# Conditional residual kernel: transpose look-ahead cut from four pairs to three, start-up PSUM slots and load order rearranged, PE warm-up matmuls added

A Trainium2 kernel in raw Bass, reviewed for correctness before it was run.

## The reference

~~~python
import numpy as np
import jax
import jax.numpy as jnp
def _softmax(x, axis=-1):
    return jax.nn.softmax(x, axis=axis)
def _gelu(x):
    return jax.nn.gelu(x, approximate=True)
def _silu(x):
    return jax.nn.silu(x)
def _sigmoid(x):
    return jax.nn.sigmoid(x)
def _layernorm(x, axis=-1, eps=1e-05):
    m = jnp.mean(x, axis=axis, keepdims=True)
    v = jnp.var(x, axis=axis, keepdims=True)
    return (x - m) / jnp.sqrt(v + eps)
def _scatter_add(tgt, idx, src, axis=0):
    return tgt.at[idx].add(src)
def _segment_sum(src, seg, n):
    return jax.ops.segment_sum(src, seg, n)
kernel_name = 'mk_cond_resid_d1_seqx_r4_7cbe75'
def setup_inputs(seed: int=0):
    np.random.seed(seed)
    _w = jnp.asarray
    def _rec_inputs():
        import jax
        import jax.numpy as jnp
        _rk = jax.random.key(seed)
        x = 7.22e-05 + 1 * jax.random.normal(jax.random.fold_in(_rk, 1), (32, 256, 256), jnp.float32)
        _lenS = 256 - jax.random.randint(jax.random.fold_in(_rk, 7), (32,), 0, max(1, 256 // 4) + 1, jnp.int32)
        _lenS2 = 256 - jax.random.randint(jax.random.fold_in(_rk, 8), (32,), 0, max(1, 256 // 4) + 1, jnp.int32)
        cond_8 = jax.random.uniform(jax.random.fold_in(_rk, 11), (32, 8), jnp.float32, 0.0, 0.999837)
        return (x, cond_8)
    x, cond_8 = _rec_inputs()
    def _L0_cond_setup():
        import jax, jax.numpy as jnp
        import numpy as np
        key = jax.random.key(seed)
        k1, k2, k3, k4, k5 = jax.random.split(key, 5)
        B, N, T, O, G = (32, 64, 256, 256, 8)
        x = jax.random.normal(k1, (B, N, T), dtype=jnp.float32)
        y = jax.random.uniform(k2, (B, G), dtype=jnp.float32)
        weight = jax.random.normal(k3, (G, O, T), dtype=jnp.float32) * (1.0 / np.sqrt(T))
        mask = jax.random.uniform(k4, (O, T), dtype=jnp.float32)
        bias = jax.random.normal(k5, (O,), dtype=jnp.float32)
        return {'x': x, 'y': y, 'weight': weight, 'mask': mask, 'bias': bias}
    _L0_cond_all = _L0_cond_setup()
    _L0_cond_in = {k: v for k, v in _L0_cond_all.items() if k in ('weight', 'mask', 'bias')}
    del _L0_cond_all
    return {'x': x, 'cond_8': cond_8, 'L0_cond_weight': _L0_cond_in['weight'], 'L0_cond_mask': _L0_cond_in['mask'], 'L0_cond_bias': _L0_cond_in['bias']}
def reference(x, cond_8, L0_cond_weight, L0_cond_mask, L0_cond_bias):
    import jax
    import jax.numpy as jnp
    def _L0_cond_ref(x, y, weight, mask, bias):
        import jax, jax.numpy as jnp
        import numpy as np
        masked_w = weight * mask[None, :, :]
        w_bot = jnp.einsum('bg,got->bot', y, masked_w)
        return jnp.einsum('bnt,bot->bno', x, w_bot) + bias
    x = x + _L0_cond_ref(x, cond_8, L0_cond_weight, L0_cond_mask, L0_cond_bias)
    return x
_drawn_inputs = setup_inputs
def setup_inputs(seed=0):
    import zlib
    import numpy as np
    out = dict(_drawn_inputs(seed))
    spreads = {}
    factors = {}
    for name, (base, spread) in spreads.items():
        noise = np.random.default_rng([zlib.crc32(name.encode()), seed]).standard_normal(out[name].shape)
        drawn = base * np.exp(spread * noise) if base else spread * noise
        out[name] = jnp.asarray(drawn.astype(out[name].dtype))
    for name, factor in factors.items():
        out[name] = (out[name] * factor).astype(out[name].dtype)
    return out
~~~

## The kernel before

This version passed the check below.

~~~python
from contextlib import ExitStack
import concourse.bass as bass
from concourse import mybir
P = 128
F32 = mybir.dt.float32
F32R = mybir.dt.float32r
ALU = mybir.AluOpType
ACT = mybir.ActivationFunctionType
AX_X = mybir.AxisListType.X
BANK = 512
XS = 4
CH = 2
def conditional_residual(nc, x, cond, weight, mask, bias, out):
    B, N, T = x.shape
    G, O, _ = weight.shape
    R = P // G
    Q = O // R
    KC = T // P
    J = N // P
    PAIRS = B // 2
    CHUNKS = Q // CH
    GEN = CHUNKS * KC
    LOADS = 16 * 2 * (CHUNKS // XS)
    PAIR = 2 * J * T
    assert O == N == T and B * R == BANK and CH * BANK == PAIR == KC * BANK and J * O == BANK
    assert PAIRS % XS == 0 and CHUNKS % XS == 0
    x_dram = x.rearrange("(i b) (p j) t -> i p b (j t)", b=2, j=J)
    out_dram = out.rearrange("(i b) (p j) o -> i p b (j o)", b=2, j=J)
    weight_dram = weight.rearrange("g (r q) t -> r g (q t)", q=Q)
    mask_dram = mask.rearrange("(r q) t -> r (q t)", q=Q)
    with ExitStack() as ctx:
        def sb(name, shape, dt=F32):
            return ctx.enter_context(nc.sbuf_tensor(name, shape, dt))
        def psum(name, shape):
            return ctx.enter_context(nc.psum_tensor(name, shape, F32))
        def sem(name):
            return ctx.enter_context(nc.semaphore(name))
        w_hi = sb("w_hi", [P, KC, B, Q, R], F32R)
        w_lo = sb("w_lo", [P, KC, B, Q, R], F32R)
        mw_hi = sb("mw_hi", [P, 2, CH, T], F32R)
        mw_lo = sb("mw_lo", [P, 2, CH, T], F32R)
        y_hi = sb("y_hi", [P, B, R], F32R)
        y_lo = sb("y_lo", [P, B, R], F32R)
        x_ring = sb("x_ring", [P, XS, PAIR])
        out_ring = sb("out_ring", [P, XS, PAIR])
        xt_hi = sb("xt_hi", [P, XS, KC, 2, J, P], F32R)
        xt_lo = sb("xt_lo", [P, XS, KC, 2, J, P], F32R)
        bias_rows = sb("bias_rows", [P, O])
        ident = sb("ident", [P, P])
        cond_rows = sb("cond_rows", [B, G])
        cond_wide = sb("cond_wide", [B, R, G])
        diag = sb("diag", [P, R])
        yt_hi = sb("yt_hi", [P, B], F32R)
        yt_lo = sb("yt_lo", [P, B])
        slots = psum("slots", [P, 4, PAIR])
        def transposes(pair):
            return slots[:, 2 * (pair % 2) + 1, :]
        def first_transposes(pair):
            return slots[:, 2 * (pair % 2), :]
        def products(pair):
            return slots[:, 2 * (pair % 2), :]
        def weighed(c, k):
            return slots[:, 2 * k + (c + 1) % 2, :]
        yt_psum = weighed(0, 1)[:, 0:B]
        cond_loaded = sem("cond_loaded")
        bias_loaded = sem("bias_loaded")
        ident_zeroed = sem("ident_zeroed")
        ident_ready = sem("ident_ready")
        cond_widened = sem("cond_widened")
        yt_ready = sem("yt_ready")
        yt_hi_ready = sem("yt_hi_ready")
        y_parts_ready = sem("y_parts_ready")
        y_ready = sem("y_ready")
        slot_moved = [sem(f"slot_moved{s}") for s in range(XS)]
        masked = sem("masked")
        mw_hi_ready = sem("mw_hi_ready")
        mw_lo_ready = sem("mw_lo_ready")
        x_loaded = [sem(f"x_loaded{s}") for s in range(XS)]
        transposed = sem("transposed")
        xt_hi_ready = sem("xt_hi_ready")
        xt_lo_ready = sem("xt_lo_ready")
        x_biased = sem("x_biased")
        products_ready = sem("products_ready")
        half_ready = sem("half_ready")
        half_done = sem("half_done")
        w_hi_ready = sem("w_hi_ready")
        evacuated = sem("evacuated")
        block = ctx.enter_context(nc.Block())
        def stage(slot):
            whole = out_ring[:, slot, :].rearrange("p (w f) -> p w f", w=2)
            return whole[:, 0, :], whole[:, 1, :]
        def mask_chunk(engine, queue, c):
            raw, masks = stage(c % XS)
            queue.wait_ge(slot_moved[c % XS], 16 * 2 * (c // XS + 1))
            engine.tensor_tensor(raw, raw, masks, ALU.mult).then_inc(masked, 1)
        def low_chunk(engine, queue, c):
            raw, _ = stage(c % XS)
            queue.wait_ge(mw_hi_ready, c + 1)
            if c >= 2:
                queue.wait_ge(products_ready, KC * (c - 1))
            engine.tensor_tensor(mw_lo[:, c % 2].rearrange("p q t -> p (q t)"), raw,
                                 mw_hi[:, c % 2].rearrange("p q t -> p (q t)").bitcast(F32),
                                 ALU.subtract).then_inc(mw_lo_ready, 1)
        @block.sync
        def _(sp):
            def load_chunk(c):
                raw, masks = stage(c % XS)
                if c >= XS:
                    sp.wait_ge(mw_lo_ready, c - XS + 1)
                cols = slice(c * CH * T, (c + 1) * CH * T)
                sp.dma_start(raw, weight_dram[:, :, cols]).then_inc(slot_moved[c % XS], 16)
                sp.dma_start(masks, mask_dram[:, cols].unsqueeze(1).broadcast_to([R, G, CH * T])
                             ).then_inc(slot_moved[c % XS], 16)
            def load_pair(i, slot):
                sp.dma_start(x_ring[:, slot, :].rearrange("p (b f) -> p b f", b=2),
                             x_dram[i]).then_inc(x_loaded[slot], 16)
            sp.dma_start(cond_rows[:], cond).then_inc(cond_loaded, 16)
            load_chunk(0)
            load_pair(0, 0)
            load_chunk(1)
            load_pair(1, 1)
            load_chunk(2)
            sp.dma_start(bias_rows[:], bias.rearrange("(a o) -> a o", a=1).broadcast_to([P, O])).then_inc(bias_loaded, 16)
            load_chunk(3)
            for c in range(XS, CHUNKS):
                load_chunk(c)
            load_pair(2, 2)
            load_pair(3, 3)
            with sp.Fori(0, PAIRS // XS - 1) as r:
                for s in range(XS):
                    sp.wait_ge(x_biased, r * XS + s + 1)
                    load_pair((r + 1) * XS + s, s)
            for s in range(XS):
                sp.wait_ge(slot_moved[s], LOADS + 16 * (PAIRS // XS + (s == XS - 1)))
        @block.gpsimd
        def _(pool):
            nc.gpsimd.memset(ident[:], 0.0).then_inc(ident_zeroed, 1)
            pool.wait_ge(ident_zeroed, 1)
            nc.gpsimd.affine_select(out=ident[:], in_=ident[:], compare_op=ALU.not_equal, fill=1.0, base=0,
                                    pattern=[[-1, P]], channel_multiplier=1).then_inc(ident_ready, 1)
            pool.wait_ge(masked, 2)
            mask_chunk(nc.gpsimd, pool, 2)
            pool.wait_ge(mw_lo_ready, 2)
            for c in range(2, CHUNKS):
                low_chunk(nc.gpsimd, pool, c)
                if c == 2:
                    mask_chunk(nc.gpsimd, pool, 3)
                if c + 2 < CHUNKS:
                    mask_chunk(nc.gpsimd, pool, c + 2)
            pool.wait_ge(bias_loaded, 16)
            def add_bias(r, s):
                pool.wait_ge(transposed, r * XS + s + 1)
                pool.wait_ge(slot_moved[s], LOADS + 16 * r)
                rows, biased = (ring[:, s, :].rearrange("p (a o) -> p a o", o=O) for ring in (x_ring, out_ring))
                nc.gpsimd.tensor_tensor(biased, rows, bias_rows[:].unsqueeze(1).broadcast_to([P, 2 * J, O]),
                                        ALU.add).then_inc(x_biased, 1)
            with pool.Fori(0, PAIRS // XS) as r:
                for s in range(XS):
                    add_bias(r, s)
        @block.tensor
        def _(pe):
            def transpose_pair(s, whole, landed):
                pe.wait_ge(x_loaded[s], landed)
                for k in range(KC):
                    for b in range(2):
                        for j in range(J):
                            src = x_ring[:, s, :].rearrange("p (b j t) -> p b j t", b=2, j=J)
                            dst = whole.rearrange("p (k b j n) -> p k b j n", k=KC, b=2, j=J)
                            last = nc.tensor.transpose(dst[:, k, b, j, :], src[:, b, j, k * P:(k + 1) * P], ident[:])
                last.then_inc(transposed, 1)
            def weigh_chunk(c):
                pe.wait_ge(mw_hi_ready, c + 1)
                pe.wait_ge(mw_lo_ready, c + 1)
                for k in range(KC):
                    if c == 1:
                        pe.wait_ge(xt_lo_ready, k + 1)
                    if c >= 2:
                        pe.wait_ge(evacuated, KC * (c - 2) + k + 1)
                    for q in range(CH):
                        high = mw_hi[:, c % 2, q, k * P:(k + 1) * P]
                        low = mw_lo[:, c % 2, q, k * P:(k + 1) * P]
                        dst = weighed(c, k)[:, q * BANK:(q + 1) * BANK]
                        ym, yl = (y[:].rearrange("p b r -> p (b r)") for y in (y_hi, y_lo))
                        nc.tensor.matmul(dst, high, ym, start=True, stop=False)
                        nc.tensor.matmul(dst, high, yl, start=False, stop=False)
                        last = nc.tensor.matmul(dst, low, ym, start=False, stop=True)
                    last.then_inc(products_ready, 1)
            def multiply_pair(i, s):
                pe.wait_ge(xt_lo_ready, i + 1)
                pe.wait_ge(evacuated, GEN + i - 1)
                for b in range(2):
                    for j in range(J):
                        dst = products(s)[:, (b * J + j) * O:(b * J + j + 1) * O]
                        for k in range(KC):
                            high, low = xt_hi[:, s, k, b, j, :], xt_lo[:, s, k, b, j, :]
                            wh, wl = (w[:, k, 2 * i + b].rearrange("p q r -> p (q r)") for w in (w_hi, w_lo))
                            nc.tensor.matmul(dst, high, wh, start=(k == 0), stop=False)
                            nc.tensor.matmul(dst, high, wl, start=False, stop=False)
                            last = nc.tensor.matmul(dst, low, wh, start=False, stop=(k == KC - 1))
                    if b == 0 and isinstance(i, int) and i == PAIRS - 1:
                        last.then_inc(half_ready, 1)
                last.then_inc(products_ready, 1)
            pe.wait_ge(ident_ready, 1)
            pe.wait_ge(cond_widened, 1)
            nc.tensor.transpose(yt_psum, cond_wide[:].rearrange("b r g -> b (r g)"),
                                ident[0:B, 0:B]).then_inc(yt_ready, 1)
            pe.wait_ge(y_ready, 2)
            transpose_pair(0, first_transposes(0), 16)
            weigh_chunk(0)
            transpose_pair(1, first_transposes(1), 16)
            for c in range(1, CHUNKS):
                weigh_chunk(c)
            for i in (2, 3):
                pe.wait_ge(evacuated, KC * (CHUNKS - 2) + i - 1)
                transpose_pair(i, transposes(i), 16)
            pe.wait_ge(evacuated, GEN)
            with pe.Fori(0, PAIRS // XS - 1) as r:
                for s in range(XS):
                    i = r * XS + s
                    multiply_pair(i, s)
                    pe.wait_ge(xt_lo_ready, i + XS - 1)
                    transpose_pair(s, transposes(s), 16 * (r + 2))
            for i in range(PAIRS - XS, PAIRS):
                multiply_pair(i, i % XS)
        @block.scalar
        def _(act):
            act.wait_ge(yt_ready, 1)
            nc.scalar.copy(yt_hi[:], yt_psum).then_inc(yt_hi_ready, 1)
            def high_chunk(c):
                raw, _ = stage(c % XS)
                act.wait_ge(masked, c + 1)
                if c >= 2:
                    act.wait_ge(products_ready, KC * (c - 1))
                nc.scalar.copy(mw_hi[:, c % 2].rearrange("p q t -> p (q t)"), raw).then_inc(mw_hi_ready, 1)
            def high_weights(c):
                for k in range(KC):
                    if k == 1 and c + 2 < CHUNKS:
                        high_chunk(c + 2)
                    act.wait_ge(products_ready, KC * c + k + 1)
                    nc.scalar.copy(w_hi[:, k, :, CH * c:CH * (c + 1), :].rearrange("p b q r -> p q b r"),
                                   weighed(c, k).rearrange("p (q b r) -> p q b r", q=CH, r=R)
                                   ).then_inc(w_hi_ready, 1)
            def high_pair(i, s, whole):
                act.wait_ge(transposed, i + 1)
                nc.scalar.copy(xt_hi[:, s].rearrange("p k b j n -> p (k b j n)"), whole).then_inc(xt_hi_ready, 1)
            def store_pair(i, s):
                act.wait_ge(evacuated, GEN + i + 1)
                act.dma_start(out_dram[i], out_ring[:, s, :].rearrange("p (b f) -> p b f", b=2)).then_inc(slot_moved[s], 16)
            high_chunk(0)
            high_pair(0, 0, first_transposes(0))
            high_chunk(1)
            for c in range(CHUNKS):
                high_weights(c)
                if c == 0:
                    high_pair(1, 1, first_transposes(1))
            for i in (2, 3):
                high_pair(i, i, transposes(i))
            with act.Fori(0, PAIRS // XS - 1) as r:
                for s in range(XS):
                    i = (r + 1) * XS + s
                    act.wait_ge(products_ready, GEN + i - XS + 1)
                    high_pair(i, s, transposes(s))
                    store_pair(i - XS, s)
            for i in range(PAIRS - XS, PAIRS - 1):
                store_pair(i, i % XS)
            for b, (done, count) in enumerate(((half_done, 1), (evacuated, GEN + PAIRS))):
                act.wait_ge(done, count)
                act.dma_start(out_dram[PAIRS - 1, :, b, :], out_ring[:, XS - 1, b * J * O:(b + 1) * J * O]
                              ).then_inc(slot_moved[XS - 1], 16)
        @block.vector
        def _(dve):
            dve.wait_ge(cond_loaded, 16)
            nc.vector.tensor_copy(cond_wide[:], cond_rows[:].unsqueeze(1).broadcast_to([B, R, G])).then_inc(cond_widened, 1)
            dve.wait_ge(ident_ready, 1)
            nc.vector.tensor_reduce(diag[:], ident[:].rearrange("p (r g) -> p r g", r=R), axis=AX_X,
                                    op=ALU.add).then_inc(y_parts_ready, 1)
            dve.wait_ge(yt_hi_ready, 1)
            nc.vector.tensor_tensor(yt_lo[:], yt_psum, yt_hi[:].bitcast(F32),
                                    ALU.subtract).then_inc(y_parts_ready, 1)
            dve.wait_ge(y_parts_ready, 2)
            for y, yt in ((y_hi, yt_hi[:].bitcast(F32)), (y_lo, yt_lo[:])):
                nc.vector.tensor_tensor(y[:], yt.unsqueeze(2).broadcast_to([P, B, R]),
                                        diag[:].unsqueeze(1).broadcast_to([P, B, R]), ALU.mult).then_inc(y_ready, 1)
            mask_chunk(nc.vector, dve, 0)
            low_chunk(nc.vector, dve, 0)
            mask_chunk(nc.vector, dve, 1)
            def low_weights(c):
                for k in range(KC):
                    dve.wait_ge(w_hi_ready, KC * c + k + 1)
                    high, low = (w[:, k, :, CH * c:CH * (c + 1), :].rearrange("p b q r -> p q b r") for w in (w_hi, w_lo))
                    nc.vector.tensor_tensor(low, weighed(c, k).rearrange("p (q b r) -> p q b r", q=CH, r=R),
                                            high.bitcast(F32), ALU.subtract).then_inc(evacuated, 1)
            def low_pair(i, s, whole):
                dve.wait_ge(xt_hi_ready, i + 1)
                high, low = (xt[:, s].rearrange("p k b j n -> p (k b j n)") for xt in (xt_hi, xt_lo))
                nc.vector.tensor_tensor(low, whole, high.bitcast(F32),
                                        ALU.subtract).then_inc(xt_lo_ready, 1)
            def finish(s, batches, done):
                cols = slice(batches.start * J * O, batches.stop * J * O)
                result = out_ring[:, s, cols].rearrange("p (a r q) -> p a r q", r=R, q=Q)
                nc.vector.tensor_tensor(result, products(s)[:, cols].rearrange("p (a q r) -> p a r q", r=R, q=Q),
                                        result, ALU.add).then_inc(done, 1)
            def finish_pair(i, s):
                dve.wait_ge(products_ready, GEN + i + 1)
                dve.wait_ge(x_biased, i + 1)
                finish(s, range(0, 2), evacuated)
            low_pair(0, 0, first_transposes(0))
            low_chunk(nc.vector, dve, 1)
            for c in range(CHUNKS):
                low_weights(c)
                if c == 0:
                    low_pair(1, 1, first_transposes(1))
            for i in (2, 3):
                low_pair(i, i, transposes(i))
            with dve.Fori(0, PAIRS // XS - 1) as r:
                for s in range(XS):
                    i = r * XS + s
                    finish_pair(i, s)
                    low_pair(i + XS, s, transposes(s))
            for i in range(PAIRS - XS, PAIRS - 1):
                finish_pair(i, i % XS)
            dve.wait_ge(x_biased, PAIRS)
            dve.wait_ge(half_ready, 1)
            finish(XS - 1, range(0, 1), half_done)
            dve.wait_ge(products_ready, GEN + PAIRS)
            finish(XS - 1, range(1, 2), evacuated)
_INS = ["x", "cond_8", "L0_cond_weight", "L0_cond_mask", "L0_cond_bias"]
def kernel(**inputs):
    import numpy as np
    import concourse.bacc as bacc
    from concourse.bass_utils import run_bass_kernel_spmd
    nc = bacc.Bacc("TRN2", target_bir_lowering=False, num_devices=1)
    arrays, args = {}, []
    for name in _INS:
        a = np.ascontiguousarray(inputs[name])
        arrays[f"in_{name}"] = a
        args.append(nc.dram_tensor(f"in_{name}", a.shape, mybir.dt.from_np(a.dtype), kind="ExternalInput").ap())
    shape = inputs["x"].shape
    out = nc.dram_tensor("out", shape, F32, kind="ExternalOutput").ap()
    conditional_residual(nc, *args, out)
    result = run_bass_kernel_spmd(nc, [arrays], core_ids=[0])
    return result.results[0]["out"]
~~~

## The change

The change takes the transpose of pair 1 out of the weight-generation phase, so only pair 0 is transposed early, into PSUM slot 2, and the weight chunks get the load queue first. In the steady loop the transposes now run three pairs ahead of the products instead of four, so an `xt` ring slot was released one pair before it is refilled and ScalarE need not wait for the current pair's product. A short run of identity matmuls keeps the PE array busy while the condition vector is being split, so that its clock is up when the weight matmuls begin.

~~~diff
--- before.py
+++ after.py
@@ -8,8 +8,10 @@
 ACT = mybir.ActivationFunctionType
 AX_X = mybir.AxisListType.X
 BANK = 512
 XS = 4
+AHEAD = 3
+WARM = 7
 CH = 2
 def conditional_residual(nc, x, cond, weight, mask, bias, out):
     B, N, T = x.shape
     G, O, _ = weight.shape
@@ -54,10 +56,9 @@
         yt_lo = sb("yt_lo", [P, B])
         slots = psum("slots", [P, 4, PAIR])
         def transposes(pair):
             return slots[:, 2 * (pair % 2) + 1, :]
-        def first_transposes(pair):
-            return slots[:, 2 * (pair % 2), :]
+        first_transposes = slots[:, 2, :]
         def products(pair):
             return slots[:, 2 * (pair % 2), :]
         def weighed(c, k):
             return slots[:, 2 * k + (c + 1) % 2, :]
@@ -117,16 +118,15 @@
             sp.dma_start(cond_rows[:], cond).then_inc(cond_loaded, 16)
             load_chunk(0)
             load_pair(0, 0)
             load_chunk(1)
-            load_pair(1, 1)
             load_chunk(2)
             sp.dma_start(bias_rows[:], bias.rearrange("(a o) -> a o", a=1).broadcast_to([P, O])).then_inc(bias_loaded, 16)
             load_chunk(3)
             for c in range(XS, CHUNKS):
                 load_chunk(c)
-            load_pair(2, 2)
-            load_pair(3, 3)
+            for i in range(1, XS):
+                load_pair(i, i)
             with sp.Fori(0, PAIRS // XS - 1) as r:
                 for s in range(XS):
                     sp.wait_ge(x_biased, r * XS + s + 1)
                     load_pair((r + 1) * XS + s, s)
@@ -171,10 +171,10 @@
             def weigh_chunk(c):
                 pe.wait_ge(mw_hi_ready, c + 1)
                 pe.wait_ge(mw_lo_ready, c + 1)
                 for k in range(KC):
-                    if c == 1:
-                        pe.wait_ge(xt_lo_ready, k + 1)
+                    if c == 1 and k == 1:
+                        pe.wait_ge(xt_lo_ready, 1)
                     if c >= 2:
                         pe.wait_ge(evacuated, KC * (c - 2) + k + 1)
                     for q in range(CH):
                         high = mw_hi[:, c % 2, q, k * P:(k + 1) * P]
@@ -203,26 +203,29 @@
             pe.wait_ge(ident_ready, 1)
             pe.wait_ge(cond_widened, 1)
             nc.tensor.transpose(yt_psum, cond_wide[:].rearrange("b r g -> b (r g)"),
                                 ident[0:B, 0:B]).then_inc(yt_ready, 1)
+            for _ in range(WARM):
+                nc.tensor.matmul(weighed(0, 0)[:, 0:P], ident[:], ident[:], start=True, stop=True)
             pe.wait_ge(y_ready, 2)
-            transpose_pair(0, first_transposes(0), 16)
-            weigh_chunk(0)
-            transpose_pair(1, first_transposes(1), 16)
-            for c in range(1, CHUNKS):
+            transpose_pair(0, first_transposes, 16)
+            for c in range(CHUNKS):
                 weigh_chunk(c)
-            for i in (2, 3):
-                pe.wait_ge(evacuated, KC * (CHUNKS - 2) + i - 1)
+            for i in range(1, AHEAD):
+                pe.wait_ge(evacuated, KC * (CHUNKS - 2) + i % 2 + 1)
                 transpose_pair(i, transposes(i), 16)
             pe.wait_ge(evacuated, GEN)
             with pe.Fori(0, PAIRS // XS - 1) as r:
                 for s in range(XS):
                     i = r * XS + s
                     multiply_pair(i, s)
-                    pe.wait_ge(xt_lo_ready, i + XS - 1)
-                    transpose_pair(s, transposes(s), 16 * (r + 2))
+                    pe.wait_ge(xt_lo_ready, i + AHEAD - 1)
+                    transpose_pair((s + AHEAD) % XS, transposes(s + AHEAD), 16 * (r + (s + AHEAD) // XS + 1))
             for i in range(PAIRS - XS, PAIRS):
                 multiply_pair(i, i % XS)
+                if i + AHEAD < PAIRS:
+                    pe.wait_ge(xt_lo_ready, i + AHEAD - 1)
+                    transpose_pair((i + AHEAD) % XS, transposes(i + AHEAD), 16 * ((i + AHEAD) // XS + 1))
         @block.scalar
         def _(act):
             act.wait_ge(yt_ready, 1)
             nc.scalar.copy(yt_hi[:], yt_psum).then_inc(yt_hi_ready, 1)
@@ -246,23 +249,24 @@
             def store_pair(i, s):
                 act.wait_ge(evacuated, GEN + i + 1)
                 act.dma_start(out_dram[i], out_ring[:, s, :].rearrange("p (b f) -> p b f", b=2)).then_inc(slot_moved[s], 16)
             high_chunk(0)
-            high_pair(0, 0, first_transposes(0))
+            high_pair(0, 0, first_transposes)
             high_chunk(1)
             for c in range(CHUNKS):
                 high_weights(c)
-                if c == 0:
-                    high_pair(1, 1, first_transposes(1))
-            for i in (2, 3):
+            for i in range(1, AHEAD):
                 high_pair(i, i, transposes(i))
             with act.Fori(0, PAIRS // XS - 1) as r:
                 for s in range(XS):
-                    i = (r + 1) * XS + s
-                    act.wait_ge(products_ready, GEN + i - XS + 1)
-                    high_pair(i, s, transposes(s))
-                    store_pair(i - XS, s)
+                    i = r * XS + s
+                    act.wait_ge(products_ready, GEN + i + AHEAD - XS + 1)
+                    high_pair(i + AHEAD, (s + AHEAD) % XS, transposes(s + AHEAD))
+                    store_pair(i, s)
             for i in range(PAIRS - XS, PAIRS - 1):
+                if i + AHEAD < PAIRS:
+                    act.wait_ge(products_ready, GEN + i + AHEAD - XS + 1)
+                    high_pair(i + AHEAD, (i + AHEAD) % XS, transposes(i + AHEAD))
                 store_pair(i, i % XS)
             for b, (done, count) in enumerate(((half_done, 1), (evacuated, GEN + PAIRS))):
                 act.wait_ge(done, count)
                 act.dma_start(out_dram[PAIRS - 1, :, b, :], out_ring[:, XS - 1, b * J * O:(b + 1) * J * O]
@@ -303,23 +307,23 @@
             def finish_pair(i, s):
                 dve.wait_ge(products_ready, GEN + i + 1)
                 dve.wait_ge(x_biased, i + 1)
                 finish(s, range(0, 2), evacuated)
-            low_pair(0, 0, first_transposes(0))
             low_chunk(nc.vector, dve, 1)
+            low_pair(0, 0, first_transposes)
             for c in range(CHUNKS):
                 low_weights(c)
-                if c == 0:
-                    low_pair(1, 1, first_transposes(1))
-            for i in (2, 3):
+            for i in range(1, AHEAD):
                 low_pair(i, i, transposes(i))
             with dve.Fori(0, PAIRS // XS - 1) as r:
                 for s in range(XS):
                     i = r * XS + s
                     finish_pair(i, s)
-                    low_pair(i + XS, s, transposes(s))
+                    low_pair(i + AHEAD, (s + AHEAD) % XS, transposes(s + AHEAD))
             for i in range(PAIRS - XS, PAIRS - 1):
                 finish_pair(i, i % XS)
+                if i + AHEAD < PAIRS:
+                    low_pair(i + AHEAD, (i + AHEAD) % XS, transposes(i + AHEAD))
             dve.wait_ge(x_biased, PAIRS)
             dve.wait_ge(half_ready, 1)
             finish(XS - 1, range(0, 1), half_done)
             dve.wait_ge(products_ready, GEN + PAIRS)
~~~

## The check

The check is the build for the chip, then a run in the instruction-level simulator with its race detector on. The run must end, and the outputs must be finite and agree with the reference within bounds. The ways it can end:

A. it passes
B. a data race: two accesses to the same memory (SBUF, PSUM or DRAM) that nothing orders, a PSUM bank conflict among them
C. a semaphore race: a wait that different increments can meet, or an increment or clear that is not ordered with a wait and can change what the wait sees
D. deadlock or hang: instructions wait on each other for ever, whether the build finds the cycle, the simulator stops, or the run times out
E. NaN or inf turns up in an output or on the way
F. wrong values: finite, but they differ from the reference by more than the check allows
G. a read of memory that was never written or still holds another tile's data, or an access out of bounds
H. the build refuses the kernel: no space, an operand or instruction that the hardware rules do not allow, or a check of the builder such as low-precision accumulation
I. the chip stops the program with an error

## The review, before the run

Constants: PAIRS=16, CHUNKS=8, KC=2, GEN=16, LOADS=64, XS=4, AHEAD=3. `slots` fills PSUM, with two banks per slot. `weighed(c,k)` uses slots 1 and 3 for even c, and 0 and 2 for odd c. Transposes use slot 1 (even pair) or 3 (odd pair); products use 0 or 2.

**Start-up PSUM**
- Warm-up writes `weighed(0, 0)[:, 0:P]`, bank 2. Nothing reads it, and chunk 0 overwrites it on the same engine with `start=True`. Meanwhile ScalarE and VectorE read `yt_psum` in bank 6, so the banks are disjoint. `ident` is covered by `pe.wait_ge(ident_ready, 1)`.
- `first_transposes` is slot 2. Its next writer is chunk 1, k=1, behind `if c == 1 and k == 1: pe.wait_ge(xt_lo_ready, 1)`. That follows VectorE's read, which itself followed ScalarE's via `xt_hi_ready`.
- Chunk 1, k=0 writes slot 0 with no wait. Nothing has used slot 0 before, so this is safe.
- `yt_psum` is overwritten by chunk 0, k=1 after `y_ready` 2, which follows both reads.
- Early transposes wait for `KC * (CHUNKS - 2) + i % 2 + 1`. Pair 1 waits for 14 (slot 3, last used by c=6, k=1). Pair 2 waits for 13 (slot 1, c=6, k=0). Both match.

**Steady loop, step i**
- PE transposes pair i+3 into the slot of pair i+1. The wait `i + AHEAD - 1` = i+2 means pair i+1's low part has been read. Safe.
- `multiply_pair` waits for `GEN + i - 1`, so pair i-2 has left the product slot. i=0 and i=1 are covered by the GEN wait.
- `xt_hi` slot (i+3)%4 last held pair i-1. ScalarE waits for products at GEN+i+3-4+1 = GEN+i, exactly i finished pairs. VectorE's older read of that slot precedes the product through `xt_lo_ready`.
- `xt_lo` is written after `finish_pair(i)`, which waited for GEN+i+1. Stronger than needed.
- `x_loaded` target `16 * (r + (s + AHEAD) // XS + 1)`: pair 3 gives 16, pair 4 gives 32, pair 7 gives 32, pair 14 gives 64. All correct.
- `x_ring` is refilled after `x_biased`, which follows `transposed` for that pair, so both readers are done.

**Tail**
- The loops cover i=0..11 and transpose pairs 3..14. At i=12 alone, PE, ScalarE and VectorE each handle pair 15 in slot 3, with `x_loaded` 64 and `xt_lo_ready` 14. `transposed`, `xt_hi_ready` and `xt_lo_ready` all end at 16.
- `store_pair` covers 0..14, and the two halves finish pair 15. Bank-split reading of that last pair is unchanged.

**Deadlock**
- VectorE now runs `low_chunk(1)` before `low_pair(0)`. It needs `mw_hi_ready` 2, so ScalarE must first pass `high_pair(0)`, which needs only PE's first transpose. PE reaches that without chunk 1. No cycle.
- Loop: PE step i needs low parts from VectorE steps i-3 and i-2 and the finish of i-2. ScalarE's high part of i+3 sits behind the store of i-1, which needs the finish of i-1, which needs PE step i-1. The bias add of pair i needs the transpose from step i-3 and the store of i-4. Every edge points backwards.

**Semaphores**
- `masked` and `mw_lo_ready` still pass from VectorE to GpSimd behind waits for 2.
- `slot_moved` has one outstanding store per slot until the final two halves. SP waits for the total.

**Legality and numerics**
- Warm-up is a 128-column fp32 matmul inside one bank, and its result is discarded. The SBUF footprint is unchanged. The hi/lo splitting is untouched.

The place that deserves the least trust is the ring arithmetic at AHEAD=3, where `GEN + i + AHEAD - XS + 1` leaves no slack. The numbers come out exact. Next is the unsynchronised run of warm-up writes to one bank, but PE matmuls complete in program order, and accumulation in the old version relied on that too.

Chances: A 91, B 3, C 1, D 2, E 0.5, F 1, G 0.5, H 1, I 0.

Forecast: A

## The result

The version passed the check.

## Why

The pass rests on counts that match the new distance of three. PAIRS is 16, XS 4, CHUNKS 8, KC 2, GEN 16. No run with a part left out is shown, so each slip below is read from the code and was not run.

**Start-up slot 2.** Pair 0 is transposed into `first_transposes = slots[:, 2, :]`, which chunk 1 takes over at k=1. The guard is `if c == 1 and k == 1: pe.wait_ge(xt_lo_ready, 1)`. VectorE increments `xt_lo_ready` only after its own read, which waited for ScalarE's through `xt_hi_ready`. Slot 0 has no earlier user, so chunk 1 at k=0 needs no guard. Keeping the old count `k + 1` would have asked for 2 at k=1. Pair 1 is now transposed later in PE's order than that wait, so PE would have waited for ever.

**Load order.** SP now issues `load_pair(1, 1)` after `load_chunk(7)`, which waits for `mw_lo_ready` 4. That needs `low_chunk` of chunk 3, hence `products_ready` 4, hence chunks 0 and 1 on PE. Those need only pair 0, which is loaded early. Had PE still transposed pair 1 between chunks 0 and 1, SP and PE would have blocked each other. The load and the transpose moved together.

**Slots taken over from the weights.** The wait is `KC * (CHUNKS - 2) + i % 2 + 1`. Pair 1 goes to slot 3, last evacuated as number 14 (chunk 6, k=1). Pair 2 goes to slot 1, last evacuated as number 13. The old `i - 1` form would have given pair 1 a wait of 12, letting PE overwrite chunk 6's product before it was evacuated.

**Steady PSUM reuse.** At step i, PE transposes pair i+3 into the slot of pair i+1. `pe.wait_ge(xt_lo_ready, i + AHEAD - 1)` asks for i+2, which says that pair i+1 has been read by VectorE, and so by ScalarE. One less would have let PE overwrite pair i+1.

**Reuse of `xt_hi` and `xt_lo`.** Pair i+3 takes the ring slot of pair i-1. ScalarE's wait `GEN + i + AHEAD - XS + 1` equals GEN+i: products of pairs 0 to i-1 are finished. VectorE writes `xt_lo` behind `finish_pair(i, s)`, which waited for GEN+i+1. A ScalarE count one lower would no longer cover pair i-1 by itself. But ScalarE also waits for `transposed` i+4, and PE transposes pair i+3 after multiplying pair i. The Trainium skill's page "PSUM — Partial Sum Buffer" says that matmuls complete in program order, so that wait too follows PE's reads of pair i-1.

**Loads and tail.** `16 * (r + (s + AHEAD) // XS + 1)` gives 16 for pair 3 and 32 for pairs 4 to 7. The loops run steps 0 to 11 and produce pairs 3 to 14. Step 12 produces pair 15 on PE, ScalarE and VectorE, each under `if i + AHEAD < PAIRS`. Leaving that branch out on PE would have left pair 15 untransposed and its consumers waiting.

**Warm-up.** The matmuls write slot 1 (bank 2), while ScalarE and VectorE read `yt_psum` in slot 3 (bank 6). Chunk 0 overwrites the result with `start=True`. Using `weighed(0, 1)` instead would have put PE writes into the bank being read and over `yt_psum` itself.

The evidence does not settle whether the distance of three or the warm-up shortens the run. No timing is shown.

## On a chip

The pass says nothing of speed: the Trainium skill's page "TensorE: Matmul & The Clock Gate" describes a free-running activity window of about 3.4 µs, so whether seven identity matmuls raise the PE clock before the weight matmuls start can only be seen on a chip. No chip run is shown, so the PSUM hand-overs between engines there rest on the semaphores in the code.

## The review in hindsight

The forecast was right. The deciding step was the steady-loop arithmetic, which named the earlier holder of each resource. Pair i+3 replaces pair i+1 in PSUM and pair i-1 in the `xt` rings. The review then matched those holders to the waits i+2 and GEN+i. Its remark that the second "leaves no slack" holds for that count alone, since ScalarE's `transposed` wait covers the same reuse through PE's program order. It also checked the one-off places with numbers: 14 and 13 for pairs 1 and 2, and `x_loaded` 64 for pair 15.

The deadlock paragraph has a real gap. It says "Every edge points backwards", but it lists neither the SP queue at start-up nor the loop's load edge.

At start-up, `load_pair(1, 1)` now stands behind `load_chunk(7)`, which depends on PE finishing chunks 0 and 1. That is harmless because PE's transpose of pair 1 now comes after chunks 0 and 1; the change puts it behind all chunks. In the loop, PE step i needs the load of pair i+3, which waits for the bias add of pair i-1 and so for the store of pair i-5. Both edges do point backwards, so the conclusion stands, but the review did not show it.

## What to carry to other kernels

When a pipeline's look-ahead changes, name for each ring and PSUM slot which earlier item held it, and work out every wait again from that item; the distances differ between resources, as i+1 and i-1 do here. Count the produced items across preamble, loop and tail, since a shorter look-ahead leaves extra ones for the tail. When a load is moved later in an in-order queue, check what the entries now ahead of it wait for and that its consumer does not stand ahead of those things in its own queue.
